# A change to a kernel

A Trainium2 kernel in raw Bass. Each change is traced through the code before it is run; then its result is given, and at the end why.

## The inputs

The reference program's inputs, by name, type and shape:

~~~text
x: float32 [6250, 256]
src: int32 [206250]
dst: int32 [206250]
edge_type_8: int32 [206250]
L0_gnn_weights: float32 [3, 8, 256, 256]
L0_gnn_roots: float32 [3, 256, 256]
L0_gnn_biases: float32 [3, 256]
L0_mix_ln1_g: float32 [256]
L0_mix_ln1_b: float32 [256]
L0_mix_Wx: float32 [256, 256]
L0_mix_bx: float32 [256]
L0_mix_Wq: float32 [32, 4]
L0_mix_Wk: float32 [32, 4]
L0_mix_Wv: float32 [32, 32]
L0_mix_Wo: float32 [256, 256]
L0_mix_bo: float32 [256]
L0_mix_ln2_g: float32 [256]
L0_mix_ln2_b: float32 [256]
L0_mix_W1: float32 [256, 1024]
L0_mix_b1: float32 [1024]
L0_mix_W2: float32 [1024, 256]
L0_mix_b2: float32 [256]
L0_ffn_router_w: float32 [8, 256]
L0_ffn_w1: float32 [8, 256, 256]
L0_ffn_b1: float32 [8, 256]
L0_ffn_w2: float32 [8, 256, 256]
L0_ffn_b2: float32 [8, 256]
~~~

## The kernel

This version passes the check below. Parts that the changes do not touch are left out, as marked.

~~~python
import numpy as np
import concourse.bass as bass
from concourse import mybir
from concourse.alu_op_type import AluOpType as ALU
from contextlib import ExitStack
FP32 = mybir.dt.float32
I32 = mybir.dt.int32
U32 = mybir.dt.uint32
ACT = mybir.ActivationFunctionType
AX = mybir.AxisListType
EPS = 1e-5
WIN = 125
WIN_A = 112
TILE = 128
TILES = 4
RING = 8
# ... lines 17 to 22 stand in the diff
    R = t["L0_gnn_weights"].shape[1]
# ... lines 24 to 30 stand in the diff
    UNITS = CHUNKS
    FILLED = -(-edges // (TILE * TILES))
    LAST_CHUNKS = FILLED - (BODIES - 1) * RING
    NT = CHUNKS * TILES
    TB = -(-NT // 128)
    full_tiles = edges // TILE
    rest = edges - full_tiles * TILE
    full_blocks = full_tiles // 128
    last_rows = full_tiles - full_blocks * 128
    H, DH = 8, 32
    KR = t["L0_mix_Wq"].shape[1]
    HK = H * KR
    FF = t["L0_mix_W1"].shape[1]
    FJ = FF // 128
    E = t["L0_ffn_w1"].shape[0]
    PADDED = 1 << 20
    QK = 4 * KR
    BDW = 2 * QK + 128
    table = [nc.dram_tensor(f"table{l}", [nodes * R, D], FP32).ap() for l in range(3)]
    table_nodes = [a.rearrange("(n r) d -> n (r d)", r=R) for a in table]
    base_dram = [nc.dram_tensor(f"base{l}", [nodes, D], FP32).ap() for l in (1, 2)]
    xn_dram = nc.dram_tensor("xn_scratch", [nodes, D], FP32).ap()
    res_dram = nc.dram_tensor("res_scratch", [nodes, D], FP32).ap()
    with ExitStack() as ctx:
        ctx.enter_context(nc.allow_non_contiguous_dma(reason="a few vectors go to a feature a partition"))
        def sb(name, shape, dt=FP32):
            return ctx.enter_context(nc.sbuf_tensor(name, shape, dt))
        def sem(name):
            return ctx.enter_context(nc.semaphore(name))
        ident = sb("ident", [128, 128])
        iota_win = sb("iota_win", [128, 2 * WIN])
        win_base = sb("win_base", [128, NW])
        neg_half = sb("neg_half", [WIN, 1])
        zero_col = sb("zero_col", [128, 1])
        act_warm = sb("act_warm", [128, 1])
        ones_row = sb("ones_row", [HK, WIN])
        head_mask = sb("head_mask", [HK, D])
        iota_e = sb("iota_e", [WIN, E])
        gather_idx = sb("gather_idx", [128, TB * 128], I32)
        targets = sb("targets", [128, TB * 128])
        ring = sb("ring", [128, RING * TILES * D])
        onehot = [sb(f"onehot{i}", [128, TILES, WIN]) for i in range(STATIC)]
        onehot_more = [sb(f"onehot_more{i}", [128, HALF, WIN]) for i in range(2)]
        W = sb("W", [128, K, ROWS * D])
# ... lines 75 to 83 stand in the diff
        xnT = sb("xnT", [128, K, WIN])
        x_bufs = [*x_in, *base_in]
        stats = sb("stats", [WIN, 6])
        mv = sb("mv", [WIN, 2])
        stats0 = sb("stats0", [WIN, 6])
        mv0 = [sb(f"mv0_{i}", [WIN, 2]) for i in range(2)]
        rstd = [sb(f"rstd{i}", [WIN, 1]) for i in range(2)]
        ln1_mv = sb("ln1_mv", [WIN, NW, 2])
        ln1_scale = sb("ln1_scale", [WIN, NW])
        ln1_shift = sb("ln1_shift", [WIN, NW])
        Wx = sb("Wx", [128, K, D])
        Wo = sb("Wo", [128, K, D])
        Wqkv = sb("Wqkv", [128, BDW])
        NV = 5 * K + FJ + 2 * E * K
        vectors = sb("vectors", [128, NV])
        cols = vectors[:, 0:5 * K].rearrange("p (i k) -> p i k", k=K)
# ... lines 100 to 157 left out
        assert 5 * PREP <= big_cols
        SP_ = max(n for n in range(1, 129) if edges % n == 0)
        ordC = edges // SP_
        assert 3 * ordC <= RING * TILES * D
# ... lines 162 to 167 left out
        assert 5 * PREP + UNITS <= big_cols
# ... lines 169 to 188 left out
        bounds_tr = sem("bounds_tr")
        bounds_done = sem("bounds_done")
        W_loaded = sem("W_loaded")
        W0_loaded = [sem(f"W0_loaded{b}") for b in range(4)]
        gnn_bias_loaded = sem("gnn_bias_loaded")
        mix_loaded = sem("mix_loaded")
        moe_loaded = sem("moe_loaded")
        ff_loaded = sem("ff_loaded")
        x0_loaded = [sem(f"x0_loaded{i}") for i in range(4)]
        x_loaded = [sem(f"x_loaded{i}") for i in range(2)]
        xn_loaded = [sem(f"xn_loaded{i}") for i in range(2)]
        base_loaded = [sem(f"base_loaded{i}") for i in range(2)]
        var_ready = sem("var_ready")
        rstd_ready = sem("rstd_ready")
        router_chain = sem("router_chain")
        b2_taken = sem("b2_taken")
# ... lines 205 to 210 stand in the diff
        y_done = sem("y_done")
        y_evac_act = sem("y_evac_act")
        y_evac_dve = sem("y_evac_dve")
        table_stored = [sem(f"table_stored{i}") for i in range(2)]
        gathered = [[sem(f"gathered{s}_{h}") for h in range(TILES // HALF)] for s in range(RING)]
        halves_ready = sem("halves_ready")
        slots_free = sem("slots_free")
        onehot_ready = sem("onehot_ready")
        onehot_used = sem("onehot_used")
        more_ready = [sem(f"more_ready{i}") for i in range(2)]
        more_used = [sem(f"more_used{i}") for i in range(2)]
        nodes_moved = sem("nodes_moved")
        summed = sem("summed")
        xhat_ready = sem("xhat_ready")
        mixT_done = sem("mixT_done")
        xhatT_ready = sem("xhatT_ready")
# ... lines 227 to 270 left out
        def stored_before(phase, turn, parity=0):
            whole = 32 if phase == 0 else 48
            earlier = (32 + 48 * (phase - 1)) * (NW // 2) if phase else 0
            return earlier + turn * whole + (4 * 16 * phase if parity else 0)
        S_CHAIN, P2_CHAIN, P3_CHAIN, R_CHAIN = 3, 15, 13, 9
        block = ctx.enter_context(nc.Block())
        def read_int(eng, at, top):
            ap = bounds[0:1, bass.ds(at, 1)] if not isinstance(at, int) else bounds[0:1, at:at + 1]
# ... lines 279 to 285 left out
        def products_before(phase, w):
            return w * 4 if phase == 0 else 4 * NW + ((phase - 1) * NW + w) * 5
        def dve_blocks_before(phase, w):
            return w if phase == 0 else NW + ((phase - 1) * NW + w) * 2
        def windows(eng, body, tail):
            last = None
            for w in range(NW):
                cur = window(w)
                body(cur, last)
                last = cur
            tail(last)
# ... lines 297 to 299 left out
        def _(sp):
# ... lines 301 to 323 left out
            for l in range(3):
                sp.dma_start(bias_bc[:, l, :], t["L0_gnn_biases"][l:l + 1, :].broadcast_to([WIN, D])
# ... lines 326 to 341 left out
            mix(mix_bc[:, 0, :], t["L0_mix_bo"].unsqueeze(0).broadcast_to([WIN, D]))
            mix(mix_bc[:, 1, :], t["L0_mix_b2"].unsqueeze(0).broadcast_to([WIN, D]))
# ... lines 344 to 348 left out
            assert n_mix == N_MIX
            sp.wait_ge(bounds_done, 1)
            passes = read_int(sp, PASSES, NW)
            with sp.Fori(0, sp.snap(passes * 3)) as p:
                before = [sp.snap(p * (of_slot * 16 * HALF) + 16 * HALF) for of_slot in (BODIES, BODIES - 1)]
                with sp.Fori(0, BODIES - 1) as turn:
                    landed = [sp.snap(turn * (16 * HALF) + n) for n in before]
# ... lines 356 to 365 left out
        def _(pool):
            lo = full_blocks * 128
            nc.gpsimd.memset(prep_i[:, lo:TB * 128], 0)
            nc.gpsimd.memset(prep_t[:, lo:TB * 128], 0)
            nc.gpsimd.memset(order_b[:, ordC - 1:ordC], PADDED)
            nc.gpsimd.memset(prep_d[:, lo:TB * 128], PADDED).then_inc(prep_zeroed, 1)
            nc.gpsimd.memset(ident[:], 1.0).then_inc(consts_made, 1)
            pool.wait_ge(consts_made, 1)
            nc.gpsimd.affine_select(out=ident[:], in_=ident[:], compare_op=ALU.is_equal, fill=0.0,
                                    base=0, pattern=[[-1, 128]], channel_multiplier=1).then_inc(consts_made, 1)
            nc.gpsimd.iota(iota_win[:, :], pattern=[[1, 2 * WIN]], base=0, channel_multiplier=0,
                           allow_small_or_imprecise_dtypes=True)
            nc.gpsimd.iota(win_base[:, :], pattern=[[WIN, NW]], base=0, channel_multiplier=0,
                           allow_small_or_imprecise_dtypes=True)
            nc.gpsimd.iota(iota_e[:, :], pattern=[[1, E]], base=0, channel_multiplier=0,
                           allow_small_or_imprecise_dtypes=True)
# ... lines 382 to 387 stand in the diff
            nc.gpsimd.memset(Wqkv[:], 0.0)
            nc.gpsimd.memset(head_mask[:], 1.0).then_inc(consts_made, 1)
            pool.wait_ge(consts_made, 3)
            mask = head_mask[:, :].rearrange("p (h d) -> p h d", h=H)
            nc.gpsimd.affine_select(out=mask, in_=mask, compare_op=ALU.is_ge, fill=0.0,
                                    base=0, pattern=[[-KR, H], [0, DH]], channel_multiplier=1).then_inc(consts_made, 1)
# ... lines 394 to 407 stand in the diff
            for l in range(3):
                for i in range(2):
                    pool.wait_ge(table_stored[i], stored_before(l + 1, 0, i))
                with pool.Fori(0, passes) as p:
                    before = pool.snap((passes * l + p) * CHUNKS)
                    for chunk in range(CHUNKS):
                        s = chunk % RING
                        if chunk >= CHUNKS - RING + LAST_CHUNKS:
                            continue
                        pool.wait_ge(slots_free, before + (chunk + 1))
                        apart(pool)
                        for j in range(TILES):
                            c = s * TILES + j
                            tile = chunk * TILES + j
                            n = min(TILE, edges - tile * TILE)
                            assert n > 0
# ... lines 424 to 428 left out
        def _(act):
            def evac_y(phase, win, blocks):
                w, parity, turn = win
                T = w + phase * NW
                if 0 in blocks and not (phase == 0 and isinstance(w, int) and w < 2):
                    act.wait_ge(table_stored[parity], stored_before(phase, turn, parity))
                for b in blocks:
                    act.wait_ge(y_done, products_before(phase, w) + (ORDERS[phase].index(b) + 1))
                    nc.scalar.copy(y_stage[parity][:, b * 2 * D:(b + 1) * 2 * D],
                                   BANK[phase][b][0:WIN, 0:2 * D]).then_inc(y_evac_act, 1)
            def store_y(phase, win):
                w, parity, _ = win
                T = w + phase * NW
                act.wait_ge(y_evac_act, T * 3 + 3)
# ... lines 443 to 446 left out
                if phase:
                    act.dma_start(rows(base_dram[phase - 1], w), y_stage[parity][:, R * D:ROWS * D]
                                  ).then_inc(table_stored[parity], 16)
            def evac_and_store(phase, win):
                w, parity, _ = win
                def store(c0, c1):
                    for p0, p1 in ((0, WIN_A), (WIN_A, WIN)):
                        act.dma_start(table_nodes[phase][w * WIN + p0:w * WIN + p1, c0 * D:c1 * D],
                                      y_stage[parity][p0:p1, c0 * D:c1 * D]).then_inc(table_stored[parity], 16)
                evac_y(phase, win, (0,))
                act.wait_ge(y_evac_act, (phase * NW + w) * 3 + 1)
                act.wait_ge(y_evac_dve, dve_blocks_before(phase, w) + 1)
                store(0, 4)
                if phase:
                    act.wait_ge(y_evac_dve, dve_blocks_before(phase, w) + 2)
                    act.dma_start(rows(base_dram[phase - 1], w), y_stage[parity][:, R * D:ROWS * D]
                                  ).then_inc(table_stored[parity], 16)
                evac_y(phase, win, (2,))
                act.wait_ge(y_evac_act, (phase * NW + w) * 3 + 2)
                store(4, 6)
                evac_y(phase, win, (3,))
                act.wait_ge(y_evac_act, (phase * NW + w) * 3 + 3)
                store(6, 8)
            def warm(function):
# ... lines 471 to 477 stand in the diff
                return a[bass.ds(w * WIN, WIN), :]
            def load_W(l):
                for k in range(K):
                    act.dma_start(W[:, k, 0:R * D].rearrange("p (r e) -> p r e", r=R),
                                  t["L0_gnn_weights"][l, :, k * 128:(k + 1) * 128, :]
                                  .rearrange("r p e -> p r e")).then_inc(W_loaded, 16)
                if l:
                    act.dma_start(W[:, :, R * D:ROWS * D],
                                  t["L0_gnn_roots"][l].rearrange("(k p) e -> p k e", p=128)).then_inc(W_loaded, 16)
            act.dma_start(x_bufs[0][:, :], rows(t["x"], 0)).then_inc(x0_loaded[0], 16)
            for b in ORDERS[0]:
                for k in range(K):
                    act.dma_start(W[:, k, b * 2 * D:(b + 1) * 2 * D].rearrange("p (r e) -> p r e", r=2),
                                  t["L0_gnn_weights"][0, 2 * b:2 * b + 2, k * 128:(k + 1) * 128, :]
                                  .rearrange("r p e -> p r e")).then_inc(W0_loaded[b], 16)
            act.wait_ge(consts_made, 5)
            warm(ACT.Copy)
# ... lines 495 to 507 stand in the diff
                store_y(0, win)
            windows(act, phase0, lambda win: evac_and_store(0, win))
            act.wait_ge(y_done, products_before(1, 0))
            load_W(1)
            for i in range(2):
                act.wait_ge(table_stored[i], stored_before(1, 0, i))
                act.wait_ge(xn_stored[i], 16 * (NW // 2))
            act.wait_ge(mix_loaded, 16 * N_MIX)
            def load_base(l, w, parity):
                if l * NW + w >= 2:
                    act.wait_ge(summed, l * NW + w - 1)
                act.dma_start(base_in[parity][:, :], rows(base_dram[l - 1], w)).then_inc(base_loaded[parity], 16)
            def phase1(cur, prev):
                w, parity, turn = cur
                if not (isinstance(w, int) and w == NW - 1):
                    if prev:
                        act.wait_ge(xhat_ready, w)
                    act.dma_start(xn_in[1 - parity][:, :], rows(xn_dram, w + 1)).then_inc(xn_loaded[1 - parity], 16)
                act.wait_ge(xn_loaded[parity], turn * 16 + 16)
                nc.scalar.activation(xhat[:, :], xn_in[parity][:, :], ACT.Identity,
                                     scale=ln1_scale[:, bass.ds(w, 1)],
                                     bias=ln1_shift[:, bass.ds(w, 1)]).then_inc(xhat_ready, 1)
                if prev:
                    copy_hT(1, prev, ACT.Relu)
# ... lines 532 to 555 left out
            def phase1_tail(win):
                copy_hT(1, win, ACT.Relu)
                evac_and_store(1, win)
                projections(win[0])
            act.wait_ge(ln1_ready, NW + 1)
            act.wait_ge(bounds_done, 1)
            act.dma_start(xn_in[0][:, :], rows(xn_dram, 0)).then_inc(xn_loaded[0], 16)
            windows(act, phase1, phase1_tail)
            act.wait_ge(mid_dve, 1)
            nc.scalar.activation(qk_all[:, :, 0:QK], qk_all[:, :, 0:QK], ACT.Exp).then_inc(mid_act, 1)
            act.wait_ge(mid_dve, 2)
            nc.scalar.activation(kexp[:, :, :], kexp[:, :, :], ACT.Exp).then_inc(mid_act, 1)
            act.wait_ge(y_done, products_before(2, 0))
            load_W(2)
            for i in range(2):
                act.wait_ge(table_stored[i], stored_before(2, 0, i))
            act.wait_ge(mid_pe, 3)
            act.dma_start(W1, t["L0_mix_W1"].rearrange("(k p) e -> p k e", p=128)).then_inc(ff_loaded, 16)
            act.dma_start(W2, t["L0_mix_W2"].rearrange("(j p) e -> p j e", p=128)).then_inc(ff_loaded, 16)
            act.wait_ge(mid_dve, 3)
            XN0 = 16 * (NW // 2)
            def copy_q(w):
                nc.scalar.copy(q_cur[:, :].rearrange("p (c j) -> p c j", c=K),
                               qk_all[:, bass.ds(w * K, K), 0:QK]).then_inc(q_ready, 1)
            copy_q(0)
            def phase2(cur, prev):
# ... lines 582 to 595 stand in the diff
                    copy_q(w + 1)
                if prev:
                    evac_y(2, prev, (2, 3))
                    store_y(2, prev)
                if prev and w < NW - 1:
                    store_res(prev)
            def take_q(w):
                act.wait_ge(qT_done, w + 1)
                nc.scalar.copy(qT[:, :], ps_a[0:HK, 0:WIN]).then_inc(qT_ready, 1)
            def xhat_transposed(win):
                act.wait_ge(mixT_done, win[0] + (NW + 1))
                for k in range(K):
                    last = nc.scalar.activation(xhatT[:, k, :], ps_a[:, k * WIN:(k + 1) * WIN], ACT.Identity,
                                                scale=cols[:, 3, k:k + 1], bias=cols[:, 4, k:k + 1])
                last.then_inc(xhatT_ready, 1)
            def gelus(win):
# ... lines 612 to 618 left out
            def store_res(win):
                w = win[0]
                act.wait_ge(res_ready, w + 1)
                act.dma_start(rows(res_dram, w), res_win[:, :]).then_inc(res_stored, 16)
            def phase2_tail(win):
                prev = window(win[0] - 1)
                copy_hT(2, win, ACT.Relu)
# ... lines 626 to 632 left out
            windows(act, phase2, phase2_tail)
# ... lines 634 to 640 left out
            def phase3(cur, prev):
                w, parity, turn = cur
                load_base(2, w, parity)
                act.dma_start(xn_in[parity][:, :], rows(res_dram, w)).then_inc(xn_loaded[parity], 16)
                if w == 0 or w >= 2:
                    warm(ACT.Exp)
                if prev:
                    squash(prev)
                    copy_hT(3, prev)
# ... lines 650 to 673 left out
            def store_out(win):
                w, parity, _ = win
                act.wait_ge(acc_done, w * E + E)
                act.dma_start(rows(t["out"], w), acc[parity][:, :]).then_inc(out_stored[parity], 16)
# ... lines 678 to 681 left out
            def phase3_tail(win):
                warm(ACT.Exp)
                squash(win)
                copy_hT(3, win)
# ... lines 686 to 689 left out
            windows(act, phase3, phase3_tail)
# ... lines 691 to 693 left out
        def _(dve):
            def evac_y(phase, win, block=None):
                w, parity, turn = win
                if block != 4:
                    if not (phase == 0 and w < 2):
                        dve.wait_ge(table_stored[parity], stored_before(phase, turn, parity))
                    dve.wait_ge(y_done, products_before(phase, w) + 1)
                    nc.vector.tensor_copy(y_stage[parity][:, 2 * D:4 * D], BANK[phase][1][0:WIN, 0:2 * D]).then_inc(y_evac_dve, 1)
                if phase and block != 1:
                    dve.wait_ge(y_done, products_before(phase, w) + 3)
                    nc.vector.tensor_tensor(y_stage[parity][:, R * D:ROWS * D], BANK[phase][4][0:WIN, 0:D],
                                            bias_bc[:, phase, :], ALU.add).then_inc(y_evac_dve, 1)
            def rsqrt(chain, done, var):
                v, bits, y, s = (newton[:, i:i + 1] for i in range(4))
                minus_half_v = newton[:, 4:5]
                nc.vector.tensor_scalar(minus_half_v, var, EPS, -0.5, ALU.add, ALU.mult)
                chain(nc.vector.tensor_scalar(v, var, EPS, None, ALU.add), done)
                chain(nc.vector.tensor_scalar(bits.bitcast(I32), v.bitcast(I32), 1, None,
                                              ALU.logical_shift_right), done)
                chain(nc.vector.tensor_scalar(y.bitcast(I32), bits.bitcast(I32), -1.0, float(0x5F3759DF),
                                              ALU.mult, ALU.add), done)
                for _ in range(3):
                    chain(nc.vector.scalar_tensor_tensor(out=s, in0=y, scalar=minus_half_v, in1=y,
                                                         op0=ALU.mult, op1=ALU.mult), done)
                    chain(nc.vector.scalar_tensor_tensor(out=y, in0=s, scalar=1.5, in1=y,
                                                         op0=ALU.add, op1=ALU.mult), done)
# ... lines 720 to 724 left out
            def gather_rows():
                dve.wait_ge(edges_loaded, 16 * EDGE_DMAS)
                nc.vector.scalar_tensor_tensor(out=prep_f, in0=prep_i, scalar=float(R), in1=prep_t,
                                               op0=ALU.mult, op1=ALU.add)
                nc.vector.tensor_copy(prep_df, prep_d).then_inc(prep_ready, 1)
            def out_of_order(i):
# ... lines 731 to 733 left out
                else:
                    once(nc.vector.tensor_reduce(order_cnt[0:SP_, :], order_c[0:SP_, :], axis=AX.X, op=ALU.add))
# ... lines 736 to 740 left out
            def units_before():
                dve.wait_ge(firsts_spread, 1)
                once(nc.vector.tensor_scalar(ends_cmp[:, :], ps_a[0:NW, 0:UNITS], thresholds[:, :], None, ALU.is_lt))
                once(nc.vector.tensor_reduce(bounds_f[:, 0:1], ends_cmp[:, :], axis=AX.X, op=ALU.add))
            def regular_case():
# ... lines 746 to 748 left out
                once(nc.vector.tensor_scalar(last_units, last_units, -1.0, 0.0, ALU.add, ALU.max))
# ... lines 750 to 753 left out
                once(nc.vector.tensor_scalar(more_of, more_of, float(1 - STATIC), None, ALU.add))
# ... lines 755 to 757 left out
                once(nc.vector.tensor_scalar(regular, general, -1.0, 1.0, ALU.mult, ALU.add))
            def unit_tables():
                once(nc.vector.tensor_scalar(all_last, win_base[0:1, :], float(WIN),
                                              float((UNITS - 1) / WIN), ALU.add, ALU.mult))
                once(nc.vector.memset(all_more, float(UNITS - STATIC)))
                once(nc.vector.tensor_scalar(repeats, general, float(NW - 1), 1.0, ALU.mult, ALU.add))
                left = CHUNKS - FILLED + 1
                once(nc.vector.tensor_scalar(frees, general, float(NW - left), float(left), ALU.mult, ALU.add))
                for at, values, whole in ((LAST, last_units, all_last), (MORE, more_of, all_more)):
                    once(nc.vector.tensor_scalar(values, values, regular, None, ALU.mult))
                    nc.vector.scalar_tensor_tensor(out=bounds[0:1, at:at + NW], in0=whole, scalar=general,
                                                   in1=values, op0=ALU.mult, op1=ALU.add)
# ... lines 770 to 777 left out
                    out_of_order((w - PREP_AT - 3) // 2)
                if ROWS_AT < w <= ROWS_AT + TB:
                    transposed_rows(w - ROWS_AT - 1)
                if w == ROWS_AT + TB + 1:
                    vectors_taken()
                if w == BOUNDS_AT + 1:
                    units_before()
                if w == BOUNDS_AT + 3:
                    regular_case()
                if w == BOUNDS_AT + 5:
                    unit_tables()
            dve.wait_ge(consts_made, 5)
            chain0 = Chain(dve_chain, dve)
            def statistics(w):
                dve.wait_ge(x0_loaded[w % 4], (w // 4 + 1) * 16)
                chain0(nc.vector.bn_stats(stats0[:, :], x_bufs[w % 4][:, :]))
# ... lines 794 to 799 stand in the diff
                    statistics(w + 1)
                if w >= 2:
                    dve.wait_ge(xn_stored[parity], turn * 16)
# ... lines 803 to 821 stand in the diff
            start = dve.alloc_register("start_dve")
            done = dve.alloc_register("done_dve")
            dve.reg_mov(done, 1)
            frees_left = dve.snap(read_int(dve, FREES, NW))
            def whole_number(reg, top):
                return dve.snap(reg, min_val=0, max_val=top)
            def onehots(out, n, nodes, col, count):
                return nc.vector.tensor_tensor(
                    out, targets[:, bass.ds(col, count)].unsqueeze(2).broadcast_to([128, count, n]),
                    nodes.unsqueeze(1).broadcast_to([128, count, n]), ALU.is_equal)
            def set_nodes(w):
                nc.vector.tensor_scalar(ps_out[1 - w % 2][:, D:D + 2 * WIN], iota_win[:, :], win_base[:, w:w + 1], None,
                                        ALU.add).then_inc(nodes_moved, 1)
            def unit(l, w, i):
                if i == STATIC - 1:
                    more_units(l, w)
# ... lines 838 to 849 left out
                onehots(onehot[i][:, :, :], WIN, nodes_next[(w - 1) % 2] if ahead else nodes_now[w % 2], col,
                        TILES).then_inc(onehot_ready, 1)
            def more_units(l, w):
                first = dve.snap(whole_number(start, LAST_TOP) + (STATIC - 1))
                with dve.Fori(first, dve.snap(first + read_int(dve, MORE + w, UNITS))) as pos:
                    n = whole_number(done, MORE_TOP)
                    col = dve.snap((pos % UNITS) * TILES)
                    for h in range(2):
                        dve.wait_ge(more_used[h], n)
                        apart(dve)
                        onehots(onehot_more[h][:, :, :], WIN, nodes_now[w % 2],
                                dve.snap(col + h * HALF), HALF).then_inc(more_ready[h], 1)
                    dve.reg_mov(done, dve.snap(n + 1))
            def summing(l, w):
                if l:
# ... lines 865 to 871 stand in the diff
                def units(w):
                    def step(*which):
                        for i in which:
                            unit(l, w, i)
                            if i == STATIC - 1 and w + 1 < NW:
                                first_units(w + 1)
                    return step
                def first_units(w):
                    for i in range(FIRST):
                        unit(l, w, i)
                dve.reg_mov(start, 0)
                set_nodes(0)
                first_units(0)
                for w in range(NW):
                    prev = window(w - 1) if w else None
# ... lines 887 to 892 left out
            def free_rest():
                with dve.Fori(0, frees_left) as _:
                    dve.sem_inc(slots_free, 1)
            def phase1(cur, prev, step):
                w = cur[0]
# ... lines 898 to 920 left out
            qmax_b = qk_max[:, :, :].unsqueeze(3).broadcast_to([WIN, NW * K, 4, KR])
# ... lines 922 to 931 left out
            for c in range(K):
                last = nc.vector.tensor_tensor(
                    kexp[:, :, c * QK:(c + 1) * QK],
                    qk_all[:, :, QK:2 * QK].rearrange("p (w c) j -> p w c j", c=K)[:, :, c, :],
                    kb[:, c, :].unsqueeze(1).broadcast_to([WIN, NW, QK]), ALU.subtract)
            last.then_inc(mid_dve, 1)
            dve.wait_ge(mid_act, 1)
            once(nc.vector.tensor_reduce(qk_sum[:, :, :], q4, axis=AX.X, op=ALU.add))
            once(nc.vector.reciprocal(qk_sum[:, :, :], qk_sum[:, :, :]))
            nc.vector.tensor_tensor(q4, q4, qk_sum[:, :, :].unsqueeze(3).broadcast_to([WIN, NW * K, 4, KR]),
# ... lines 942 to 950 left out
            def phase2(cur, prev, step):
                w, parity, turn = cur
# ... lines 953 to 958 left out
                if w < NW - 1:
                    attended(cur)
                if prev and w < NW - 1:
                    residual(prev)
            def attended(cur):
                w, parity, turn = cur
                done = w * P2_CHAIN + NW * S_CHAIN
                chain = Chain(dve_chain, dve)
                dve.wait_ge(xn_loaded[parity], turn * 16 + (16 + 16 * (NW // 2)))
                dve.wait_ge(x_loaded[parity], turn * 16 + 16)
                chain(nc.vector.tensor_tensor(fx[:, :], xn_in[parity][:, :], mix_bc[:, 0, :], ALU.add), done)
                dve.wait_ge(attn_done, w + 1)
                chain(nc.vector.tensor_tensor(fx[:, :], ps_a[0:WIN, 0:D], fx[:, :], ALU.add), done)
# ... lines 972 to 977 left out
                chain(nc.vector.scalar_tensor_tensor(out=r0[parity][:, :], in0=fx[:, :], scalar=0.5,
                                                     in1=x_in[parity][:, :], op0=ALU.add, op1=ALU.add), done)
                chain(nc.vector.tensor_tensor(r0[parity][:, :], r0[parity][:, :], mix_bc[:, 1, :], ALU.add), done)
                assert chain.n == P2_CHAIN, chain.n
            def residual(win):
                w, parity, _ = win
                if not (isinstance(w, int) and w == 0):
                    dve.wait_ge(res_stored, w * 16)
                dve.wait_ge(ffo_done, w + 1)
                nc.vector.tensor_tensor(res_win[:, :], ps_tr[0:WIN, D:2 * D], r0[parity][:, :], ALU.add).then_inc(res_ready, 1)
# ... lines 988 to 994 left out
            def layer_out(cur):
                w, parity, turn = cur
# ... lines 997 to 999 left out
                dve.wait_ge(xn_loaded[parity], turn * 16 + (16 + 2 * 16 * (NW // 2)))
                chain(nc.vector.scalar_tensor_tensor(out=fx[:, :], in0=h_sum[:, :], scalar=0.5,
                                                     in1=xn_in[parity][:, :], op0=ALU.mult, op1=ALU.add), done)
# ... lines 1003 to 1009 left out
                if not (isinstance(w, int) and w < 2):
                    dve.wait_ge(out_stored[parity], turn * 16)
                chain(nc.vector.tensor_tensor(acc[parity][:, :], fx[:, :], xhat[:, :], ALU.add), done)
# ... lines 1013 to 1017 left out
            def router(win):
# ... lines 1019 to 1029 left out
                chain(nc.vector.tensor_scalar(small[:, 5:6], top8[:, 0:1], top8[:, 1:2], 1e-12, ALU.add, ALU.max), done)
# ... lines 1031 to 1036 left out
                nc.vector.tensor_tensor(combine[:, :], pick[:, 0, :], pick[:, 1, :], ALU.add).then_inc(comb_ready, 1)
                dve.wait_ge(comb_ready, w + 1)
                assert chain.n == R_CHAIN, chain.n
            def take(win, experts):
                w, parity, turn = win
                for e in experts:
                    if e % 2 == 0:
                        dve.wait_ge(down_done, w * E + (e + 2))
                    nc.vector.scalar_tensor_tensor(
                        out=acc[parity][:, :], in0=(ps_b, ps_c)[e // 2 % 2][0:WIN, e % 2 * D:(e % 2 + 1) * D],
                        scalar=combine[:, e:e + 1], in1=acc[parity][:, :],
                        op0=ALU.mult, op1=ALU.add).then_inc(acc_done, 1)
                    dve.wait_ge(acc_done, w * E + (e + 1))
            def take_b2(win):
                w, parity, _ = win
                dve.wait_ge(b2_done, w + 1)
                nc.vector.tensor_tensor(acc[parity][:, :], acc[parity][:, :], ps_a[0:WIN, 0:D],
                                        ALU.add).then_inc(b2_taken, 1)
                dve.wait_ge(b2_taken, w + 1)
            def phase3(cur, prev, step):
                step(3)
                if prev:
                    assert layer_out(prev) == P3_CHAIN
# ... lines 1060 to 1066 left out
                if prev and cur[0] < NW - 1:
# ... lines 1068 to 1076 left out
            def phase3_tail(win):
                assert layer_out(win) == P3_CHAIN
# ... lines 1079 to 1082 left out
        def _(pe):
# ... lines 1084 to 1092 left out
                for src, half in ((prep_f, 0), (prep_df, 1)):
                    nc.tensor.transpose(ps_out[half][:, 0:128], src[:, b * 128:(b + 1) * 128],
                                        ident[:, :]).then_inc(prep_tr, 1)
            def vectors_transposed():
                pe.wait_ge(mix_loaded, 16 * N_MIX)
                pe.wait_ge(prep_ev, 2 * TB)
                nc.tensor.transpose(ps_out[0][:, 0:NV], vector_rows[:, :], ident[0:NV, 0:NV]).then_inc(prep_tr, 1)
            def firsts_to_blocks():
                pe.wait_ge(prep_ev, 2 * TB)
                firsts = targets[0:1, 0:NT].rearrange("p (c j) -> p c j", j=TILES)[:, :, 0]
                nc.tensor.matmul(ps_a[0:NW, 0:UNITS], ones_row[0:1, 0:NW], firsts, start=True,
                                 stop=True).then_inc(firsts_spread, 1)
            def bounds_transposed():
                pe.wait_ge(prep_chain, 5)
                nc.tensor.matmul(ps_a[0:1, 0:NW], bounds_f[:, 0:1], ident[0:NW, 0:NW], start=True, stop=True)
                nc.tensor.matmul(ps_a[0:1, NW:NW + 1], order_cnt[:, 0:1], ones_col[:, :], start=True,
# ... lines 1109 to 1116 stand in the diff
                last.then_inc(tr_done, 1)
            def products(phase, win, blocks=None):
                w, parity, _ = win
                T = w + phase * NW
                pe.wait_ge(hT_ready, T + 1)
                for b in blocks or ORDERS[phase]:
                    if phase == 0 and b == 1 and w:
                        pe.wait_ge(y_evac_dve, w)
                    if phase == 0 and b != 1 and w:
                        pe.wait_ge(y_evac_act, (w - 1) * 3 + (0, 2, 3).index(b) + 1)
                    if phase and b == 1:
                        pe.wait_ge(y_evac_act, T * 3)
                        pe.wait_ge(y_evac_dve, dve_blocks_before(phase, w))
                    if phase and b == 2:
                        pe.wait_ge(y_evac_act, T * 3 + 1)
                    if phase and b == 4:
                        pe.wait_ge(y_evac_dve, dve_blocks_before(phase, w) + 1)
                    if phase and b == 3:
                        pe.wait_ge(y_evac_dve, dve_blocks_before(phase, w) + 2)
                    if phase == 0 and w == 0:
                        pe.wait_ge(W0_loaded[b], 16 * K)
                    n = 2 * D if b < 4 else D
                    for k in range(K):
                        last = nc.tensor.matmul(BANK[phase][b][0:WIN, 0:n], hT[parity][:, k, :],
# ... lines 1141 to 1151 stand in the diff
                    vectors_transposed()
                if w == BOUNDS_AT:
# ... lines 1154 to 1160 stand in the diff
            passes = pe.snap(read_int(pe, PASSES, NW))
            landed = None
            def whole_number(reg, top):
                return pe.snap(reg, min_val=0, max_val=top)
            def add_tile(w, lhsT, slot, j, first=False, last=False):
                return nc.tensor.matmul(ps_out[w % 2][0:WIN, 0:D], lhsT,
                                        ring[:, bass.ds(slot + j * D, D)], start=first, stop=last)
            def unit(l, w, i):
                last = i == STATIC - 1
                if last:
                    pe.reg_mov(start, read_int(pe, LAST + w, LAST_TOP))
                k = (l * NW + w) * STATIC + i
                pos = pe.snap(whole_number(start, LAST_TOP) + (0 if last else i))
                slot = pe.snap((pos % RING) * (TILES * D))
                if i == 0 and l * NW + w >= 2:
                    pe.wait_ge(summed, l * NW + w - 1)
# ... lines 1177 to 1205 left out
            def output_transposed(phase, win):
                pe.wait_ge(summed, (phase - 1) * NW + win[0] + 1)
                transform(phase, win, h_sum)
            pe.wait_ge(mix_loaded, 16 * N_MIX)
            pe.wait_ge(W_loaded, 16 * (K + 1))
            def phase1(cur, prev, unit):
                w = cur[0]
# ... lines 1213 to 1221 left out
                for k in range(K):
                    last = nc.tensor.transpose(ps_a[:, (K + k) * WIN:(K + k + 1) * WIN],
                                               xn_in[cur[1]][:, k * 128:(k + 1) * 128], ident[0:WIN, 0:WIN])
                last.then_inc(mixT_done, 1)
                unit(5)
                if prev:
                    products(1, prev, (1, 0))
# ... lines 1229 to 1234 left out
                if prev:
                    products(1, prev, (4,))
                if w < NW - 1:
                    queries_keys_values(w)
                if w == NW - 1:
                    products(1, prev, (2, 3))
                unit(6)
                if prev and w < NW - 1:
                    products(1, prev, (2, 3))
# ... lines 1244 to 1258 left out
            def phase1_tail(win):
                output_transposed(1, win)
                products(1, win)
# ... lines 1262 to 1310 left out
            def phase2(cur, prev, unit):
                w = cur[0]
# ... lines 1313 to 1328 left out
                if prev:
                    products(2, prev, (1, 0))
# ... lines 1331 to 1333 left out
                if prev:
                    products(2, prev, (4,))
                if prev and w < NW - 1:
                    down_projection(prev)
                if w == NW - 1:
                    products(2, prev, (2, 3))
                unit(6)
                if prev and w < NW - 1:
                    products(2, prev, (2, 3))
# ... lines 1343 to 1348 left out
            def phase2_tail(win):
                prev = window(win[0] - 1)
                output_transposed(2, win)
                products(2, win)
# ... lines 1353 to 1366 left out
            def tokens_transposed(win):
                pe.wait_ge(t_ready, win[0] + 1)
                transform(3, win, xhat)
            def experts(win, part):
                w, parity, _ = win
                def logits():
                    pe.wait_ge(hT_ready, w + (3 * NW + 1))
                    for k in range(K):
                        last = nc.tensor.matmul(ps_a[0:WIN, 0:E], hT[parity][:, k, :], rwT[:, k, :],
                                                start=(k == 0), stop=(k == K - 1))
                    last.then_inc(logits_done, 1)
                def up(e):
                    if e >= 2:
                        pe.wait_ge(act_done, w * E + (e - 1))
                    for f in range(K):
                        for k in range(K):
                            last = nc.tensor.matmul(ps_y[e % 2][:, f * WIN:(f + 1) * WIN],
                                                    w1e[:, e, k, f * 128:(f + 1) * 128], hT[parity][:, k, :],
# ... lines 1385 to 1432 left out
            def phase3(cur, prev, unit):
                w = cur[0]
# ... lines 1435 to 1462 left out
~~~

## The check

Each version is built for the chip and then run in the instruction-level simulator with its race detector on. The run must end, and the outputs must be finite and agree with the reference within bounds. A version can fail by a data race, a semaphore race, a deadlock, NaN or inf, wrong values, a read of memory that it has not written, or a refusal by the build. The simulator fills memory that was never written with NaN and refuses most reads of bytes that still belong to an earlier tile.

## Change 1, to the kernel above

~~~diff
--- before.py
+++ after.py
@@ -17,6 +17,7 @@
 STATIC = 7
 FIRST = 3
 HALF = 2
+LN1 = 5
 def gps_program(nc, t):
     nodes, D = t["x"].shape
     edges = t["src"].shape[0]
@@ -24,7 +25,7 @@
     ROWS = R + 1
     K = D // 128
     NW = nodes // WIN
-    assert nodes % WIN == 0 and NW % 2 == 0
+    assert nodes % WIN == 0 and NW % 2 == 0 and NW % LN1 == 0
     body_edges = TILE * TILES * RING
     BODIES = -(-edges // body_edges)
     CHUNKS = BODIES * RING
@@ -75,9 +76,11 @@
         bias_bc = sb("bias_bc", [WIN, 3, D])
         y_stage = [sb(f"y_stage{i}", [WIN, ROWS * D]) for i in range(2)]
         x_in = [sb(f"x_in{i}", [WIN, D]) for i in range(2)]
-        xn_in = [sb(f"xn_in{i}", [WIN, D]) for i in range(2)]
+        xn_rows = [sb(f"xn_in{i}", [128, D]) for i in range(2)]
+        xn_in = [a[0:WIN, :] for a in xn_rows]
         base_in = [sb(f"base_in{i}", [WIN, D]) for i in range(2)]
-        hT = [sb(f"hT{i}", [128, K, WIN]) for i in range(2)]
+        hT_rows = [sb(f"hT{i}", [128, K, 128]) for i in range(2)]
+        hT = [a[:, :, 0:WIN] for a in hT_rows]
         h_sum = sb("h_sum", [WIN, D])
         xhat = sb("xhat", [WIN, D])
         xhatT = sb("xhatT", [128, K, WIN])
@@ -205,6 +208,8 @@
         dve_chain = sem("dve_chain")
         xn_ready = sem("xn_ready")
         ln1_ready = sem("ln1_ready")
+        ln1_vars = sem("ln1_vars")
+        ln1_scaled = sem("ln1_scaled")
         xn_stored = [sem(f"xn_stored{i}") for i in range(2)]
         tr_done = sem("tr_done")
         hT_ready = sem("hT_ready")
@@ -382,6 +387,8 @@
             nc.gpsimd.iota(thresholds[:, :], pattern=[[0, 1]], base=WIN, channel_multiplier=WIN,
                            allow_small_or_imprecise_dtypes=True)
             nc.gpsimd.memset(neg_half[:], -0.5)
+            for i in range(2):
+                nc.gpsimd.memset(xn_rows[i][:, :], 0.0)
             nc.gpsimd.memset(zero_col[:], 0.0)
             nc.gpsimd.memset(ones_row[:], 1.0)
             nc.gpsimd.memset(ones_col[:], 1.0)
@@ -394,14 +401,19 @@
             pool.wait_ge(consts_made, 4)
             nc.gpsimd.affine_select(out=mask, in_=mask, compare_op=ALU.is_ge, fill=0.0,
                                     base=KR - 1, pattern=[[KR, H], [0, DH]], channel_multiplier=-1).then_inc(consts_made, 1)
+            def ln1_scales(turn):
+                c0, c1 = (turn - 1) * LN1, turn * LN1
+                pool.wait_ge(ln1_vars, turn)
+                nc.gpsimd.tensor_tensor(ln1_scale[:, c0:c1], ln1_mv[:, c0:c1, 1],
+                                        neg_half[:, :].broadcast_to([WIN, LN1]), ALU.pow).then_inc(ln1_scaled, 1)
             pool.wait_ge(consts_made, 5)
             for w in range(NW):
                 pool.wait_ge(var_ready, w + 1)
                 nc.gpsimd.tensor_tensor(rstd[w % 2][:, :], mv0[w % 2][:, 1:2], neg_half[:, :],
                                         ALU.pow).then_inc(rstd_ready, 1)
-            pool.wait_ge(var_ready, NW + 1)
-            nc.gpsimd.tensor_tensor(ln1_scale[:, :], ln1_mv[:, :, 1], neg_half[:, :].broadcast_to([WIN, NW]),
-                                    ALU.pow).then_inc(rstd_ready, 1)
+                if w > LN1 and w % LN1 == 1:
+                    ln1_scales(w // LN1)
+            ln1_scales(NW // LN1)
             pool.wait_ge(bounds_done, 1)
             passes = read_int(pool, PASSES, NW)
             pool.wait_ge(prep_ev, 2 * TB + 1)
@@ -471,7 +483,7 @@
                 nc.scalar.activation(act_warm[:, :], zero_col[:, :], function)
             def copy_hT(phase, win, function=ACT.Copy):
                 w, parity, _ = win
-                act.wait_ge(tr_done, w + (phase * NW + 1))
+                act.wait_ge(tr_done, w + ((phase - 1) * NW + 1))
                 nc.scalar.activation(hT[parity][:, :, :], ps_tr[:, 0:K * WIN].rearrange("p (k n) -> p k n", k=K),
                                      function).then_inc(hT_ready, 1)
             def rows(a, w):
@@ -495,13 +507,10 @@
             def phase0(cur, prev):
                 w, parity, turn = cur
                 act.wait_ge(xn_ready, w + 1)
-                if w == 0:
-                    copy_hT(0, cur)
                 act.dma_start(rows(xn_dram, w), xn_in[parity][:, :]).then_inc(xn_stored[parity], 16)
                 if w + 4 < NW:
                     act.dma_start(x_bufs[w % 4][:, :], rows(t["x"], w + 4)).then_inc(x0_loaded[w % 4], 16)
                 if prev:
-                    copy_hT(0, cur)
                     phase0_tail(prev)
             def phase0_tail(win):
                 evac_y(0, win, (0, 2, 3))
@@ -582,14 +591,15 @@
                 w, parity, turn = cur
                 if w == 0:
                     warm(ACT.Gelu)
-                load_base(1, w, parity)
-                act.dma_start(xn_in[parity][:, :], rows(xn_dram, w)).then_inc(xn_loaded[parity], 16)
-                act.dma_start(x_in[parity][:, :], rows(t["x"], w)).then_inc(x_loaded[parity], 16)
                 if prev:
                     xhat_transposed(prev)
                     copy_hT(2, prev, ACT.Relu)
                     if w < NW - 1:
                         gelus(prev)
+                load_base(1, w, parity)
+                act.dma_start(xn_in[parity][:, :], rows(xn_dram, w)).then_inc(xn_loaded[parity], 16)
+                act.dma_start(x_in[parity][:, :], rows(t["x"], w)).then_inc(x_loaded[parity], 16)
+                if prev:
                     evac_y(2, prev, (0,))
                 if w < NW - 1:
                     take_q(w)
@@ -794,6 +804,16 @@
                 apart(dve)
                 chain0(nc.vector.bn_aggr(mv0[w % 2][:, :], stats0[:, :]))
                 nc.vector.tensor_scalar(mv0[w % 2][:, 1:2], mv0[w % 2][:, 1:2], EPS, None, ALU.add).then_inc(var_ready, 1)
+            def features_first(w, parity):
+                if w >= 2:
+                    dve.wait_ge(y_done, products_before(0, w - 1))
+                for q in range(4):
+                    for n in range(4):
+                        for k in range(K):
+                            last = nc.vector.transpose(
+                                hT_rows[parity][q * 32:(q + 1) * 32, k, n * 32:(n + 1) * 32],
+                                xn_rows[parity][n * 32:(n + 1) * 32, k * 128 + q * 32:k * 128 + (q + 1) * 32])
+                last.then_inc(hT_ready, 1)
             def phase0(cur, prev):
                 w, parity, turn = cur
                 if w + 1 < NW:
@@ -803,19 +823,22 @@
                 dve.wait_ge(rstd_ready, w + 1)
                 nc.vector.tensor_scalar(xn_in[parity][:, :], x_bufs[w % 4][:, :], mv0[parity][:, 0:1], rstd[parity][:, :],
                                         ALU.subtract, ALU.mult).then_inc(xn_ready, 1)
+                dve.wait_ge(xn_ready, w + 1)
+                features_first(w, parity)
                 prepare(w)
                 if prev:
                     evac_y(0, prev)
-                dve.wait_ge(xn_ready, w + 1)
                 chain0(nc.vector.bn_stats(stats[:, :], xn_in[parity][:, :]))
                 apart(dve)
                 nc.vector.bn_aggr(ln1_mv[:, w, :], stats[:, :]).then_inc(ln1_ready, 1)
+                if w % LN1 == LN1 - 1:
+                    dve.wait_ge(ln1_ready, w + 1)
+                    nc.vector.tensor_scalar(ln1_mv[:, w + 1 - LN1:w + 1, 1], ln1_mv[:, w + 1 - LN1:w + 1, 1], EPS, None,
+                                            ALU.add).then_inc(ln1_vars, 1)
             statistics(0)
             windows(dve, phase0, lambda win: evac_y(0, win))
             assert chain0.n == S_CHAIN * NW
-            dve.wait_ge(ln1_ready, NW)
-            nc.vector.tensor_scalar(ln1_mv[:, :, 1], ln1_mv[:, :, 1], EPS, None, ALU.add).then_inc(var_ready, 1)
-            dve.wait_ge(rstd_ready, NW + 1)
+            dve.wait_ge(ln1_scaled, NW // LN1)
             nc.vector.scalar_tensor_tensor(out=ln1_shift[:, :], in0=ln1_mv[:, :, 0], scalar=-1.0,
                                            in1=ln1_scale[:, :], op0=ALU.mult, op1=ALU.mult).then_inc(ln1_ready, 1)
             dve.wait_ge(gnn_bias_loaded, 16 * 3)
@@ -865,7 +888,7 @@
                     dve.wait_ge(base_loaded[w % 2], 16 * ((l - 1) * (NW // 2) + w // 2 + 1))
                 dve.wait_ge(onehot_used, (l * NW + w + 1) * STATIC)
                 if 1 <= l * NW + w <= 2 * NW:
-                    dve.wait_ge(tr_done, NW + l * NW + w)
+                    dve.wait_ge(tr_done, l * NW + w)
                 nc.vector.tensor_tensor(h_sum[:, :], ps_out[w % 2][0:WIN, 0:D],
                                         base_in[w % 2][:, :] if l else bias_bc[:, 0, :], ALU.add).then_inc(summed, 1)
             def layer(l, body, tail):
@@ -1109,8 +1132,7 @@
                                  stop=True).then_inc(bounds_tr, 1)
             def transform(phase, win, src):
                 T = win[0] + phase * NW
-                if not (isinstance(T, int) and T == 0):
-                    pe.wait_ge(hT_ready, T)
+                pe.wait_ge(hT_ready, T)
                 for k in range(K):
                     last = nc.tensor.transpose(ps_tr[:, k * WIN:(k + 1) * WIN], src[:, k * 128:(k + 1) * 128],
                                                ident[0:WIN, 0:WIN])
@@ -1141,11 +1163,7 @@
                                                 W[:, k, b * 2 * D:b * 2 * D + n], start=(k == 0), stop=(k == K - 1))
                     last.then_inc(y_done, 1)
             def phase0(cur, prev):
-                w, parity, _ = cur
-                pe.wait_ge(xn_ready, w + 1)
-                transform(0, cur, xn_in[parity])
-                if prev:
-                    products(0, prev)
+                w = cur[0]
                 if ROWS_AT <= w < ROWS_AT + TB:
                     transposed_rows(w - ROWS_AT)
                 if w == ROWS_AT + TB:
@@ -1154,7 +1172,8 @@
                     firsts_to_blocks()
                 if w == BOUNDS_AT + 2:
                     bounds_transposed()
-            windows(pe, phase0, lambda win: products(0, win))
+                products(0, cur)
+            windows(pe, phase0, lambda win: None)
             start = pe.alloc_register("start_pe")
             done = pe.alloc_register("done_pe")
             pe.reg_mov(done, 1)
~~~

### Trace

1. The hunks in order.
- Constant `LN1 = 5`; assert `NW % LN1 == 0`.
- `xn_in` becomes a 125-row view of `xn_rows` [128, D]; `hT` becomes a 125-column view of `hT_rows` [128, K, 128].
- New semaphores `ln1_vars`, `ln1_scaled`.
- Pool: memset of `xn_rows` to zero; `ln1_scales(turn)` in groups of five windows.
- ACT: `copy_hT` waits `tr_done` NW lower; `copy_hT(0, ·)` removed; in phase 2 `load_base` and the `xn_in` and `x_in` loads move behind `xhat_transposed`, `copy_hT`, `gelus`.
- DVE: new `features_first` (32×32 transposes `xn_rows` to `hT_rows`, increments `hT_ready`); the `xn_ready` wait moves up; EPS added per group; final wait on `ln1_scaled`; `summing` waits `tr_done` NW lower.
- PE: `transform` always waits `hT_ready`; phase 0 loses `transform` and runs `products(0, cur)`.

2. Space and shapes. The growth is K·3·4 bytes per `hT` buffer and no extra bytes per partition for `xn_rows`; the total cannot be formed from the printed lines. D is 256 if `H, DH = 8, 32` spans it, so K = 2.

3. Transpose indices. For q=1, n=3, k=1: the output is `hT_rows[32:64, 1, 96:128]`, the input `xn_rows[96:128, 160:192]`. Feature 128+32+i lands on partition 32+i of k=1, and node 96+j in column 96+j. That matches what the PE transpose gave. Rows 125..127 feed columns 125..127, which the view `hT` excludes. Those rows are written only by the Pool memset. Is it ordered before the first read? It precedes `memset(head_mask...).then_inc(consts_made, 1)` on the same Pool queue, and DVE opens with `dve.wait_ge(consts_made, 5)`. This is the path that already carries `neg_half` and `ones_row`, which have no increments of their own; the Trainium skill, "GPSIMD Engine Reference", gives each core its own partitions in FIFO order, so the increment follows each core's memset.

4. Legality of the operand. The Trainium skill, "VectorE: DVE Perf Modes", states that the DVE transpose works on 32×32 blocks, SBUF to SBUF. Each instruction here is one such block with a single input, so the two-input quadrant hang does not apply. Starts are 0, 32, 64, 96. For q ≠ n the input and output quadrants differ; the skill mentions free any-quadrant routing with at most 32 active partitions for the shuffle path, and 32 are active here. Whether the builder accepts this for a transpose is not printed, so a residual risk of refusal stays.

5. `hT_ready` and `hT` in phase 0. DVE increments once per window, NW in total, as `copy_hT(0, ·)` did, so `pe.wait_ge(hT_ready, T + 1)` and `w + (3 * NW + 1)` keep their values. Window w overwrites `hT_rows[parity]`, last read by `products(0, w-2)`. The wait is `y_done >= products_before(0, w - 1)`: w=2 gives 4, w=3 gives 8, w=NW-1 gives 4(NW-2), each the count after the four blocks of window w-2. The read of `xn_rows` follows `dve.wait_ge(xn_ready, w + 1)`. The next write of `xn_in[parity]` comes two windows later on DVE, behind chain waits. At the change of phase, ACT's first `copy_hT(1, 0)` writes `hT[0]` after `act.wait_ge(y_done, products_before(1, 0))`. DVE's NW increments all precede that count, so ACT's increments never mix with them.

6. Progress in phase 0. PE `products(0, w)` needs `hT_ready >= w+1`, `y_evac_dve >= w` and ACT's evacuation of w-1. DVE window w runs `features_first(w)`, `prepare(w)`, `evac_y(0, w-1)`; the last needs only `products(0, w-1)`. ACT window w needs `xn_ready >= w+1`, then evacuates w-1. No cycle there. PE window w now runs after `products(0, w-1)`, which needs DVE's `evac_y(0, w-2)` from DVE window w-1. DVE `prepare(w)` consumes PE work of window w-1 or earlier: `transposed_rows(w - ROWS_AT - 1)`, `units_before` at BOUNDS_AT+1, `regular_case` at +3. PE window w-1 needs only DVE window w-2 finished and `features_first(w-2)`. PE's `bounds_transposed` at BOUNDS_AT+2 waits `prep_chain >= 5` from DVE window BOUNDS_AT+1, which needs PE only up to BOUNDS_AT. The bodies of `transposed_rows` and `BANK` are left out. The order on PE between preparation work and products is unchanged in kind: products(w-1), preparation w, products(w), against preparation w, products(w) before.

7. The waits removed with `transform(0, ·)`. `pe.wait_ge(xn_ready, ...)` was one of PE's routes to `consts_made` for `ident`. PE's first product now waits `hT_ready >= 1`, raised by DVE after `consts_made >= 5`, which also covers `ident` unless ROWS_AT is 0, where the left-out waits decide. ACT's reload of `x_bufs[w % 4]` still follows `xn_ready >= w+1`.

8. `tr_done` counts. Phase 0 no longer increments. `transform(1, w)` gives count w+1; `copy_hT(1, w)` waits w+1; phase 2 waits NW+w+1; phase 3 waits 2NW+w+1. In `summing`, l=0, w=1 waits 1, the transpose of window 0's `h_sum`; l=2, w=0 waits 2NW, the last of phase 2. `transform(1, 0)` waits `hT_ready >= NW`, reached by DVE. Other `tr_done` waits could sit in left-out lines; none is printed.

9. The ln1 groups. DVE raises `ln1_vars` to g at w = 5g-1, after `ln1_ready >= w+1`. Pool calls `ln1_scales(1)` at w=6, `(2)` at w=11, up to w = NW-4 giving NW/5-1, then `ln1_scales(NW // LN1)`. Every group runs once. At w=6 Pool waits for DVE's window 4, which needs from Pool only `rstd_ready >= 5`. DVE later writes other columns of `ln1_mv`, disjoint from those Pool reads. `dve.wait_ge(ln1_scaled, NW // LN1)` precedes the shift, and `ln1_ready` still ends at NW+1 for ACT. `var_ready` and `rstd_ready` end at NW with no printed higher wait.

10. Phase 2 loads moved later. A write-after-read protection only grows when the load moves behind more waits. Is there a cycle? The loads of window w now need `mixT_done >= NW+w`, `tr_done >= NW+w` and the inputs of `gelus(prev)`. These concern window w-1: `summed` for w-1 needs `base_loaded` of w-1, and `xhat` of w-1 comes from `attended(w-1)`, using loads of w-1. The consumers of window w's loads are `attended(w)`, which after its first instruction follows `take_q(w)` via `attn_done`, and `summing(1, w)`. `take_q(w)` already stood behind `gelus(prev)`, so `attended(w)` beyond its first instruction already depended on these steps. `load_base` waits `summed >= NW+w-1`, met earlier. The last window and tails lie partly in left-out lines.

11. Weighing. No printed line gives a certain fault. The riskiest new access is the DVE rewrite of `hT_rows[parity]`, closed by `dve.wait_ge(y_done, products_before(0, w - 1))`; next is the read of rows 125..127, closed by the memset under `consts_made >= 5`. The cross-quadrant transpose and the left-out phase 2 lines remain open risks. The forecast is a pass.

Verdict before the run: it passes the check (chance of passing: 66 in 100).

### Result

The version passed the check.

## Why change 1 passed

A near version failed with a data race:

~~~text
RaceCondition: Serialization hazard (Pool instruction with Q7 core 6 writing SBUF partitions 96-111 then Pool instruction with Q7 core 0 writing SBUF partitions 96-111): the earlier instruction is Pool instruction #16 and engine Pool is only synchronized with Pool instructions through #9 when the current instruction issues; two Q7 cores both reading, or both writing, the same 16 SBUF partitions at the same time can corrupt data and hang the Pool engine (seen on trn2 hardware). Make the Pool engine wait for the earlier instruction's completion before it issues the current one.
Earlier instruction:
[cut]
~~~

From that version to this one:

~~~diff
--- before.py
+++ after.py
@@ -389,5 +389,5 @@
             nc.gpsimd.memset(neg_half[:], -0.5)
             for i in range(2):
-                nc.gpsimd.memset(xn_rows[i][96:128, :], 0.0)
+                nc.gpsimd.memset(xn_rows[i][:, :], 0.0)
             nc.gpsimd.memset(zero_col[:], 0.0)
             nc.gpsimd.memset(ones_row[:], 1.0)
~~~

The riskiest spot was the new Pool memset of `xn_rows`. It is needed because `features_first` transposes rows 96:128 of `xn_rows`, while `xn_in` covers only rows 0:125.

The near version zeroed `xn_rows[i][96:128, :]`. Q7 cores in a Pool compute instruction count from the operand's start partition, so core 0 writes partitions 96-111 there. In a 128-partition instruction from partition 0, core 6 writes 96-111. The message reports that pair: core 6 in Pool instruction #16, then core 0, with Pool synchronized only through #9. The deciding rule is the message's: two cores must not write the same 16 partitions at once. The hazard is real on trn2. The Trainium skill, "GPSIMD Engine Reference", adds that consecutive Pool instructions are no barrier between cores.

The report is cut, so the pair is not named. The later instruction is a 96:128 memset, the only line that differs. The earlier one is a Pool write from partition 0 that covers 96-111, such as the `neg_half` memset just before it, with no wait after `pool.wait_ge(consts_made, 1)`.

`xn_rows[i][:, :]` starts at partition 0, like the printed neighbouring memsets and iotas, so each partition stays with one core. `dve.wait_ge(consts_made, 5)` then precedes the first read.

The trace in hindsight. The forecast was right. Step 3 decided it: the memset covers rows 125..127 under `consts_made >= 5`, but it never tied the core map to the memset's start partition 0, the point that broke the near version. Step 6 has two false statements. "PE window w-1 needs only DVE window w-2 finished and `features_first(w-2)`": this does not hold for the products of that window. `products(0, w-1)` waits `hT_ready >= w`, so `features_first(w-1)`, and `y_evac_dve >= w-1`, from DVE window w-1, both issued before `prepare(w)`; still no cycle. "the last needs only `products(0, w-1)`": from window 2 on, DVE's `evac_y` also waits on `table_stored[parity]`, ACT's store of the window two earlier. Steps 6, 7, 8 and 10 rested on left-out lines; D = 256 was a guess. The result settles that the build accepts the cross-quadrant transpose and that phase 2 ends in the simulator; on a chip, not run.

To carry over. When a change adds a Pool compute instruction among unsynchronized Pool neighbours, check its start partition: with a nonzero start, a different Q7 core lands on partitions that an earlier instruction's core may still be writing.
